# A change to a kernel

A Trainium2 kernel in Tile for eight cores. Each change is traced through the code before it is run; then its result is given, and at the end why.

## The inputs

From the reference program:

~~~python
kernel_name = 'mk_adaln_ffn_d1_seqx_r4_23ee62'
~~~

The reference program's inputs, by name, type and shape, before any split over the cores:

~~~text
x: bfloat16 [2, 1024, 256]
cond_256: bfloat16 [2, 64]
L0_cond_q_right: bfloat16 [4, 64]
L0_cond_spectral_gate: bfloat16 [1, 1, 1, 64]
L0_ffn_Wr: bfloat16 [8, 256]
L0_ffn_W1: bfloat16 [8, 256, 1024]
L0_ffn_b1: bfloat16 [8, 1024]
L0_ffn_W2: bfloat16 [8, 1024, 256]
L0_ffn_b2: bfloat16 [8, 256]
~~~

## The kernel

This version passes the check below.

~~~python
import numpy as np
import concourse.bass as bass
import concourse.tile as tile
from concourse import mybir
from concourse.libnrt import (
    PhysicalAddress,
    get_dma_mask_from_physical,
    logical_to_physical_core_id,
)
BF = mybir.dt.bfloat16
F32 = mybir.dt.float32
ALU = mybir.AluOpType
ACTF = mybir.ActivationFunctionType
AX = mybir.AxisListType
ET = mybir.EngineType
GROUPS = [list(range(8))]
EPS = 1e-8
E7 = 7
def input_shard_spec():
    return {"x": ("core_a", ("core_b", "hbm"), None)}
def _sign_table():
    s = np.array([[0, -1, -1, -1], [1, 0, -1, 1], [1, 1, 0, -1], [1, -1, 1, 0]], float)
    r = np.zeros((4, 4, 4))
    which = [[0, 1, 2, 3], [1, 0, 3, 2], [2, 3, 0, 1], [3, 2, 1, 0]]
    sign = [[1, -1, -1, -1], [1, 1, 1, -1], [1, -1, 1, 1], [1, 1, -1, 1]]
    conj = [1, -1, -1, -1]
    for i in range(4):
        for j in range(4):
            n = which[i][j]
            r[i, j, n] = sign[i][j] * conj[n]
    both = np.stack([r, np.einsum("im,mjn->ijn", s, r)])
    tab = np.zeros((2, 2, 2, 4, 4))
    for jj in range(2):
        for k in range(2):
            tab[jj, :, k] = both[:, :, 2 * k + jj, :]
    return tab
def _constants():
    import ml_dtypes
    tab = _sign_table().reshape(2, 2, 2, 2, 2, 4)
    return tab.transpose(5, 0, 1, 3, 2, 4).reshape(4, 32).astype(ml_dtypes.bfloat16)
def kernel(tc, ins, outs):
    nc = tc.nc
    x, cond, qr, gate = ins["x"], ins["cond_256"], ins["L0_cond_q_right"], ins["L0_cond_spectral_gate"]
    wr, w1, b1, w2, b2 = (ins["L0_ffn_" + n] for n in ("Wr", "W1", "b1", "W2", "b2"))
    consts = nc.inline_tensor(_constants(), name="consts")
    out_v = outs[0][:, :, :].flatten().rearrange("(r p i f) -> p r i f", r=8, p=128, i=2)
    engines = {ET.PE, ET.Activation, ET.DVE, ET.Pool, ET.SP}
    flat = "p a b -> p (a b)"
    with (
        tc.sbuf_pool(name="sb", bufs=1) as sb,
        tc.psum_pool(name="ps", bufs=1) as ps,
        tc.manual_schedule(engines=engines),
    ):
        banks = [ps.tile([128, 512], F32, name=f"bank{n}") for n in range(8)]
        y = [banks[i][:, 0:256] for i in range(2)]
        hbank = [[banks[2 + p][:, 256 * i : 256 * i + 256] for p in range(4)] for i in range(2)]
        sgn, acol, rcol, acol2 = banks[7][:, 0:16], banks[7][:, 16:18], banks[6][:, 0:4], banks[6][:, 4:6]
        rot_ps = [[banks[o][:, 0:128], banks[6 + o][:, 0:128]] for o in range(2)]
        lps, tps = [banks[i][:, 256:264] for i in range(2)], banks[7][:, 256:272]
        wz = sb.tile([128, 256], BF, name="wz")
        nc.vector.memset(wz[:], 0.0)
        ident = sb.tile([128, 128], BF, name="ident")
        nc.vector.memset(ident[:], 1.0)
        nc.scalar.preload_act_table(ACTF.Gelu)
        xt = sb.tile([128, 2, 256], BF, name="xt")
        nc.sync.dma_start(xt[:], x[:, :, :].flatten().rearrange("(p i d) -> p i d", p=128, i=2))
        r4 = sb.tile([4, 64], BF, name="r4")
        nc.scalar.dma_start(r4[:], qr[:, :])
        a2 = sb.tile([2, 64], BF, name="a2")
        nc.sync.dma_start(a2[:], cond[:, :])
        tab = sb.tile([4, 32], BF, name="tab")
        nc.gpsimd.dma_start(tab[:], consts[:, :])
        b1r = sb.tile([128, 128], BF, name="b1r")
        nc.vector.memset(b1r[:], 0.0)
        nc.gpsimd.dma_start(b1r[0:8, :], b1[E7, :].rearrange("(k p) -> k p", k=8))
        nc.gpsimd.affine_select(ident[:], ident[:], [[-1, 128]], ALU.is_equal, 0.0, base=0, channel_multiplier=1)
        wrr = sb.tile([128, 256], BF, name="wrr")
        nc.vector.memset(wrr[:], 0.0)
        nc.gpsimd.dma_start(wrr[0:8, :], wr[:, :])
        gcol = sb.tile([128, 1], BF, name="gcol")
        with nc.allow_non_contiguous_dma(reason="a column"):
            nc.scalar.dma_start(gcol[:], gate[0, 0, :, :].rearrange("n c -> c n")[None, :, :].broadcast_to([2, 64, 1]))
        w1t = sb.tile([128, 2, 1024], BF, name="w1t")
        w1v = w1[E7, :, :].rearrange("(k p) f -> p k f", k=2)
        nc.sync.dma_start(w1t[:, :, 0:512], w1v[:, :, 0:512])
        nc.sync.dma_start(w1t[:, :, 512:1024], w1v[:, :, 512:1024])
        w2t = sb.tile([128, 8, 256], BF, name="w2t")
        w2v = w2[E7, :, :].rearrange("(k p) d -> p k d", k=8)
        nc.sync.dma_start(w2t[:, 0:4], w2v[:, 0:4])
        nc.sync.dma_start(w2t[:, 4:8], w2v[:, 4:8])
        b2b = sb.tile([128, 256], BF, name="b2b")
        nc.sync.dma_start(b2b[:], b2[E7 : E7 + 1, :].broadcast_to([128, 256]))
        mhalf = sb.tile([128, 2], F32, name="mhalf")
        nc.gpsimd.memset(mhalf[:], -0.5)
        mask = sb.tile([128, 64], BF, name="mask")
        nc.vector.tensor_tensor(mask[:], ident[:, 0:64], ident[:, 64:128], ALU.add)
        row0 = sb.tile([128, 128], BF, name="row0")
        nc.vector.memset(row0[:], 0.0)
        nc.vector.memset(row0[0:1, :], 1.0)
        def warm(n):
            for _ in range(n):
                nc.tensor.matmul(banks[5][:, 0:256], wz[:, 0:128], wz[:], start=True, stop=True)
        def transpose_x(i, k):
            nc.tensor.matmul(
                y[k][:, 128 * i : 128 * i + 128], xt[:, i, 128 * k : 128 * k + 128], ident[:], start=True, stop=True
            )
        def bias(i, p):
            nc.tensor.matmul(
                hbank[i][p].rearrange("p (f t) -> p f t", f=2),
                b1r[:],
                ident[:, 2 * p : 2 * p + 2, None].broadcast_to([128, 2, 128]),
                start=(i == 0),
                stop=False,
                skip_group_check=True,
            )
        warm(9)
        transpose_x(0, 0)
        transpose_x(1, 0)
        halves = [slice(64 * jj, 64 * jj + 64) for jj in range(2)]
        for jj, half in enumerate(halves):
            nc.tensor.matmul(sgn[half], r4[:], tab[:, 16 * jj : 16 * jj + 16], start=True, stop=True)
            nc.tensor.matmul(rcol[half], r4[:], ident[0:4, 0:4], start=True, stop=True)
        for jj, half in enumerate(halves):
            nc.tensor.matmul(acol[half], a2[:], ident[0:2, 0:2], start=True, stop=True)
            nc.tensor.matmul(acol2[half], a2[:], ident[0:2, 0:2], start=True, stop=True)
        transpose_x(0, 1)
        transpose_x(1, 1)
        bias(0, 0)
        bias(0, 1)
        bias(0, 2)
        bias(0, 3)
        m0 = sb.tile([128, 8], F32, name="m0")
        m = sb.tile([128, 8], BF, name="m")
        sq = sb.tile([128, 6], F32, name="sq")
        nrm = sb.tile([128, 2], F32, name="nrm")
        n2 = sb.tile([128, 2], F32, name="n2")
        rs = sb.tile([128, 2], F32, name="rs")
        s = sb.tile([128, 1], F32, name="s")
        nc.scalar.activation(sq[:, 0:4], rcol, ACTF.Square, accum_out=nrm[:, 0:1])
        nc.scalar.activation(sq[:, 4:6], acol2, ACTF.Square, accum_out=nrm[:, 1:2])
        nc.vector.tensor_scalar(m0[:], sgn[:, 0:8], acol[:, 0:1], None, ALU.mult)
        nc.vector.scalar_tensor_tensor(m[:], sgn[:, 8:16], acol[:, 1:2], m0[:], ALU.mult, ALU.add)
        nc.vector.tensor_scalar(n2[:], nrm[:], EPS, None, ALU.add)
        nc.gpsimd.tensor_tensor(rs[:], n2[:], mhalf[:], ALU.pow)
        xT = sb.tile([128, 2, 256], BF, name="xT")
        nc.scalar.copy(xT[:, 0], y[0])
        nc.scalar.copy(xT[:, 1], y[1])
        rot = sb.tile([128, 2, 2, 2, 64], BF, name="rot")
        for o in range(2):
            nc.vector.tensor_tensor(
                rot[:, o].rearrange("p k i c -> p (k i) c"),
                mask[:, None, :].broadcast_to([128, 4, 64]),
                m[:, 4 * o : 4 * o + 4, None].broadcast_to([128, 4, 64]),
                ALU.mult,
            )
        nc.vector.tensor_scalar(s[:], gcol[:], rs[:, 0:1], rs[:, 1:2], ALU.mult, ALU.mult)
        xr = sb.tile([128, 2, 256], BF, name="xr")
        wrT = sb.tile([128, 2, 8], BF, name="wrT")
        def rotate(o, i):
            cols = slice(128 * i, 128 * i + 128)
            for k in range(2):
                nc.tensor.matmul(
                    rot_ps[o][i], rot[:, o, k].rearrange(flat), xT[:, k, cols], start=(k == 0), stop=(k == 1)
                )
        rotate(0, 0)
        for k in range(2):
            nc.tensor.matmul(tps[:, 8 * k : 8 * k + 8], wrr[:, 128 * k : 128 * k + 128], ident[:, 0:8], start=True, stop=True)
        nc.scalar.mul(wrT[:], tps.rearrange("p (k e) -> p k e", k=2), 0.5)
        rotate(1, 0)
        rotate(0, 1)
        rotate(1, 1)
        for i in range(2):
            cols = slice(128 * i, 128 * i + 128)
            nc.scalar.mul(xr[:, 0, cols], rot_ps[0][i], s[:])
        nc.vector.tensor_scalar(xr[:, 1, 0:128], rot_ps[1][0], s[:], None, ALU.mult)
        bias(1, 0)
        bias(1, 1)
        bias(1, 2)
        hT = sb.tile([128, 2, 8, 128], BF, name="hT")
        def first(i, p):
            for f in range(2):
                for k in range(2):
                    nc.tensor.matmul(
                        hbank[i][p][:, 128 * f : 128 * f + 128],
                        w1t[:, k, 256 * p + 128 * f : 256 * p + 128 * f + 128],
                        xr[:, k, 128 * i : 128 * i + 128],
                        start=False,
                        stop=(k == 1 and f == 1),
                        skip_group_check=True,
                    )
        def act(i, p):
            nc.scalar.activation(
                hT[:, i, 2 * p : 2 * p + 2, :].rearrange(flat), hbank[i][p], ACTF.Gelu
            )
        def second(i, p):
            for f in range(2 * p, 2 * p + 2):
                nc.tensor.matmul(y[i], hT[:, i, f, :], w2t[:, f, :], start=(f == 0), stop=(f == 7))
        def logits(i):
            for k in range(2):
                nc.tensor.matmul(lps[i], xr[:, k, 128 * i : 128 * i + 128], wrT[:, k, :], start=(k == 0), stop=(k == 1))
        mx = sb.tile([128, 2], F32, name="mx")
        u = sb.tile([128, 2, 8], F32, name="u")
        v = sb.tile([128, 2, 8], F32, name="v")
        e = sb.tile([128, 2, 8], F32, name="e")
        se = sb.tile([128, 2], F32, name="se")
        p7 = sb.tile([128, 2], F32, name="p7")
        xb = sb.tile([128, 256], F32, name="xb")
        yo = [sb.tile([128, 256], BF, name=f"yo{i}") for i in range(2)]
        def largest(i):
            nc.vector.tensor_reduce(mx[:, i : i + 1], lps[i], AX.X, ALU.max)
        def tanh(i):
            nc.scalar.activation(u[:, i], lps[i], ACTF.Tanh, scale=-1.0, bias=mx[:, i : i + 1])
        def invert(i):
            nc.vector.tensor_scalar(v[:, i], u[:, i], 1.0, None, ALU.add)
            nc.vector.reciprocal(v[:, i], v[:, i])
        def prob(i):
            one = slice(i, i + 1)
            nc.vector.tensor_scalar(e[:, i], v[:, i], 1.0, -4.0, ALU.mult, ALU.add, accum_out=se[:, one])
            nc.vector.reciprocal(se[:, one], se[:, one])
            nc.vector.scalar_tensor_tensor(p7[:, one], v[:, i, E7 : E7 + 1], -0.5, se[:, one], ALU.add, ALU.mult)
        def finish(i, base):
            nc.vector.scalar_tensor_tensor(yo[i][:], y[i], p7[:, i : i + 1], base, ALU.mult, ALU.add)
        logits(0)
        largest(0)
        for p in range(4):
            first(0, p)
            act(0, p)
            if p == 0:
                tanh(0)
                nc.vector.tensor_scalar(xr[:, 1, 128:256], rot_ps[1][1], s[:], None, ALU.mult)
                invert(0)
        second(0, 0)
        logits(1)
        largest(1)
        tanh(1)
        prob(0)
        first(1, 0)
        act(1, 0)
        nc.tensor.matmul(y[0], row0[:], b2b[:], start=False, stop=False)
        for p in range(1, 4):
            second(0, p)
        invert(1)
        finish(0, xt[:, 0, :])
        prob(1)
        nc.vector.scalar_tensor_tensor(xb[:], b2b[:], p7[:, 1:2], xt[:, 1, :], ALU.mult, ALU.add)
        bias(1, 3)
        for p in range(1, 4):
            first(1, p)
            act(1, p)
        for p in range(4):
            second(1, p)
        finish(1, xb[:])
        groups = [[(0,), (1, 2, 3), (4, 5, 6, 7)], [(0,), (1, 2, 3), (4, 5), (6, 7)]]
        remote = [(i, ranks) for i in range(2) for ranks in groups[i][1:]]
        got = [sb.tile([128, len(ranks), 256], BF, name=f"got{n}") for n, (_, ranks) in enumerate(remote)]
        with tc.collective(replica_groups=GROUPS, shared_outs=[t[:] for t in got], sems=len(got)) as cc:
            masks = _masks()
            for arm in tc.SwitchCoreId([ET.Pool], n=256):
                rank = arm.logical % 8
                if rank == 0:
                    cc.wait_entry_barrier(synchronizes=[])
                    for sem, t, (_, ranks) in zip(cc.sems, got, remote):
                        cc.wait_inc(sem, sum(bin(masks[r]).count("1") for r in ranks), acquire=[t[:]])
                else:
                    dst = PhysicalAddress.from_phys(
                        logical_to_physical_core_id(arm.logical - rank, arm.node_id_4, trn_type="TRN2"),
                        node_id=arm.node_id_4,
                    )
                    for sem, t, (i, ranks) in zip(cc.sems, got, remote):
                        if rank in ranks:
                            cc.remote_dma(
                                t[:, ranks.index(rank), :],
                                yo[i][:],
                                remote_sem=sem,
                                pid=dst.pnc,
                                routing_id=dst.rid,
                                dma_engine_mask=masks[rank],
                            )
        for arm in tc.SwitchCoreId([ET.SP], n=256):
            if arm.logical % 8 == 0:
                for i in range(2):
                    nc.sync.dma_start(out_v[:, 0, i, :], yo[i][:])
                    for t, (j, ranks) in zip(got, remote):
                        if i == j:
                            nc.sync.dma_start(out_v[:, ranks[0] : ranks[-1] + 1, i, :], t[:])
def _masks():
    masks = []
    for r in range(8):
        m = 0xFFFF
        for node in range(4):
            for lg in range(0, 128, 8):
                ps = logical_to_physical_core_id(lg + r, node, trn_type="TRN2")
                pd = logical_to_physical_core_id(lg, node, trn_type="TRN2")
                m &= get_dma_mask_from_physical(ps, pd)
        masks.append(m)
    return masks
~~~

## The check

Each version is built for the chip and then run in the instruction-level simulator with its race detector on. The run must end, and the outputs must be finite and agree with the reference within bounds. A version can fail by a data race, a semaphore race, a deadlock, NaN or inf, wrong values, a read of memory that it has not written, or a refusal by the build. The simulator fills memory that was never written with NaN and refuses most reads of bytes that still belong to an earlier tile. Tile gives a tile its slot at its first write; tiles of one tag take their slots in the order in which the code first writes them, while other ready work may be reordered; a deadlock over slots is found when the kernel is built.

## Change 1, to the kernel above

~~~diff
--- before.py
+++ after.py
@@ -56,7 +56,7 @@
         hbank = [[banks[2 + p][:, 256 * i : 256 * i + 256] for p in range(4)] for i in range(2)]
         sgn, acol, rcol, acol2 = banks[7][:, 0:16], banks[7][:, 16:18], banks[6][:, 0:4], banks[6][:, 4:6]
         rot_ps = [[banks[o][:, 0:128], banks[6 + o][:, 0:128]] for o in range(2)]
-        lps, tps = [banks[i][:, 256:264] for i in range(2)], banks[7][:, 256:272]
+        lps, tps = [banks[6 + i][:, 384:392] for i in range(2)], banks[7][:, 256:272]
         wz = sb.tile([128, 256], BF, name="wz")
         nc.vector.memset(wz[:], 0.0)
         ident = sb.tile([128, 128], BF, name="ident")
@@ -90,13 +90,8 @@
         nc.sync.dma_start(w2t[:, 4:8], w2v[:, 4:8])
         b2b = sb.tile([128, 256], BF, name="b2b")
         nc.sync.dma_start(b2b[:], b2[E7 : E7 + 1, :].broadcast_to([128, 256]))
-        mhalf = sb.tile([128, 2], F32, name="mhalf")
-        nc.gpsimd.memset(mhalf[:], -0.5)
         mask = sb.tile([128, 64], BF, name="mask")
         nc.vector.tensor_tensor(mask[:], ident[:, 0:64], ident[:, 64:128], ALU.add)
-        row0 = sb.tile([128, 128], BF, name="row0")
-        nc.vector.memset(row0[:], 0.0)
-        nc.vector.memset(row0[0:1, :], 1.0)
         def warm(n):
             for _ in range(n):
                 nc.tensor.matmul(banks[5][:, 0:256], wz[:, 0:128], wz[:], start=True, stop=True)
@@ -119,9 +114,9 @@
         halves = [slice(64 * jj, 64 * jj + 64) for jj in range(2)]
         for jj, half in enumerate(halves):
             nc.tensor.matmul(sgn[half], r4[:], tab[:, 16 * jj : 16 * jj + 16], start=True, stop=True)
+            nc.tensor.matmul(acol[half], a2[:], ident[0:2, 0:2], start=True, stop=True)
+        for jj, half in enumerate(halves):
             nc.tensor.matmul(rcol[half], r4[:], ident[0:4, 0:4], start=True, stop=True)
-        for jj, half in enumerate(halves):
-            nc.tensor.matmul(acol[half], a2[:], ident[0:2, 0:2], start=True, stop=True)
             nc.tensor.matmul(acol2[half], a2[:], ident[0:2, 0:2], start=True, stop=True)
         transpose_x(0, 1)
         transpose_x(1, 1)
@@ -133,17 +128,15 @@
         m = sb.tile([128, 8], BF, name="m")
         sq = sb.tile([128, 6], F32, name="sq")
         nrm = sb.tile([128, 2], F32, name="nrm")
-        n2 = sb.tile([128, 2], F32, name="n2")
         rs = sb.tile([128, 2], F32, name="rs")
         s = sb.tile([128, 1], F32, name="s")
+        xT = sb.tile([128, 2, 256], BF, name="xT")
+        nc.scalar.copy(xT[:, 0], y[0])
         nc.scalar.activation(sq[:, 0:4], rcol, ACTF.Square, accum_out=nrm[:, 0:1])
         nc.scalar.activation(sq[:, 4:6], acol2, ACTF.Square, accum_out=nrm[:, 1:2])
         nc.vector.tensor_scalar(m0[:], sgn[:, 0:8], acol[:, 0:1], None, ALU.mult)
         nc.vector.scalar_tensor_tensor(m[:], sgn[:, 8:16], acol[:, 1:2], m0[:], ALU.mult, ALU.add)
-        nc.vector.tensor_scalar(n2[:], nrm[:], EPS, None, ALU.add)
-        nc.gpsimd.tensor_tensor(rs[:], n2[:], mhalf[:], ALU.pow)
-        xT = sb.tile([128, 2, 256], BF, name="xT")
-        nc.scalar.copy(xT[:, 0], y[0])
+        nc.gpsimd.tensor_scalar(rs[:], nrm[:], EPS, -0.5, ALU.add, ALU.pow)
         nc.scalar.copy(xT[:, 1], y[1])
         rot = sb.tile([128, 2, 2, 2, 64], BF, name="rot")
         for o in range(2):
@@ -175,7 +168,6 @@
         nc.vector.tensor_scalar(xr[:, 1, 0:128], rot_ps[1][0], s[:], None, ALU.mult)
         bias(1, 0)
         bias(1, 1)
-        bias(1, 2)
         hT = sb.tile([128, 2, 8, 128], BF, name="hT")
         def first(i, p):
             for f in range(2):
@@ -204,7 +196,7 @@
         e = sb.tile([128, 2, 8], F32, name="e")
         se = sb.tile([128, 2], F32, name="se")
         p7 = sb.tile([128, 2], F32, name="p7")
-        xb = sb.tile([128, 256], F32, name="xb")
+        xb = sb.tile([128, 2, 256], F32, name="xb")
         yo = [sb.tile([128, 256], BF, name=f"yo{i}") for i in range(2)]
         def largest(i):
             nc.vector.tensor_reduce(mx[:, i : i + 1], lps[i], AX.X, ALU.max)
@@ -218,8 +210,10 @@
             nc.vector.tensor_scalar(e[:, i], v[:, i], 1.0, -4.0, ALU.mult, ALU.add, accum_out=se[:, one])
             nc.vector.reciprocal(se[:, one], se[:, one])
             nc.vector.scalar_tensor_tensor(p7[:, one], v[:, i, E7 : E7 + 1], -0.5, se[:, one], ALU.add, ALU.mult)
-        def finish(i, base):
-            nc.vector.scalar_tensor_tensor(yo[i][:], y[i], p7[:, i : i + 1], base, ALU.mult, ALU.add)
+        def base(i):
+            nc.vector.scalar_tensor_tensor(xb[:, i], b2b[:], p7[:, i : i + 1], xt[:, i, :], ALU.mult, ALU.add)
+        def finish(i):
+            nc.vector.scalar_tensor_tensor(yo[i][:], y[i], p7[:, i : i + 1], xb[:, i], ALU.mult, ALU.add)
         logits(0)
         largest(0)
         for p in range(4):
@@ -229,27 +223,29 @@
                 tanh(0)
                 nc.vector.tensor_scalar(xr[:, 1, 128:256], rot_ps[1][1], s[:], None, ALU.mult)
                 invert(0)
+        prob(0)
+        base(0)
         second(0, 0)
         logits(1)
         largest(1)
         tanh(1)
-        prob(0)
         first(1, 0)
         act(1, 0)
-        nc.tensor.matmul(y[0], row0[:], b2b[:], start=False, stop=False)
-        for p in range(1, 4):
-            second(0, p)
+        second(0, 1)
+        bias(1, 2)
+        second(0, 2)
+        bias(1, 3)
+        second(0, 3)
         invert(1)
-        finish(0, xt[:, 0, :])
+        finish(0)
         prob(1)
-        nc.vector.scalar_tensor_tensor(xb[:], b2b[:], p7[:, 1:2], xt[:, 1, :], ALU.mult, ALU.add)
-        bias(1, 3)
+        base(1)
         for p in range(1, 4):
             first(1, p)
             act(1, p)
         for p in range(4):
             second(1, p)
-        finish(1, xb[:])
+        finish(1)
         groups = [[(0,), (1, 2, 3), (4, 5, 6, 7)], [(0,), (1, 2, 3), (4, 5), (6, 7)]]
         remote = [(i, ranks) for i in range(2) for ranks in groups[i][1:]]
         got = [sb.tile([128, len(ranks), 256], BF, name=f"got{n}") for n, (_, ranks) in enumerate(remote)]
~~~

### Trace

1. Hunks in the diff's order.
- `lps` moves from banks 0/1 columns 256:264 to banks 6/7 columns 384:392.
- `mhalf` and `row0` go, with their memsets.
- The small matmuls regroup: `sgn` with `acol` (bank 7), then `rcol` with `acol2` (bank 6).
- `n2` goes. `xT` and its first copy move ahead of the Square activations. `rs` comes from one Pool `tensor_scalar`.
- `bias(1, 2)` leaves the early block.
- `xb` grows to [128, 2, 256] F32. `base(i)` is new, and `finish` loses an argument.
- The tail runs `prob(0)`, `base(0)` earlier, drops the `row0` matmul, and puts `bias(1, 2)` and `bias(1, 3)` between the calls of `second(0, ·)`.

2. Columns of banks 6 and 7. Bank 6 holds `rcol` 0:4, `acol2` 4:6, `rot_ps[0][1]` 0:128, and now `lps[0]` 384:392. Bank 7 holds `sgn` 0:16, `acol` 16:18, `rot_ps[1][1]` 0:128, `tps` 256:272, and now `lps[1]` 384:392. 384 lies above 128 and 272, and 392 is below 512. No bytes overlap.

3. Does the `start=True` of `logits(0)` harm a group open in bank 6? The Trainium skill (PSUM page) says such a matmul clears the bits of the whole 2 KiB bank over its quadrants, and not the data. The last group there is `rotate(0, 1)`, ended by `stop=(k == 1)` earlier on PE. Its result is read by `nc.scalar.mul(xr[:, 0, cols], rot_ps[0][i], s[:])` with i=1, traced before `logits(0)`. Nothing later accumulates into columns 0:128. Inside the logits, k=0 clears and overwrites, and k=1 adds to set bits.

4. Bank 7 for `logits(1)`: `rotate(1, 1)` closed earlier, and its reader `nc.vector.tensor_scalar(xr[:, 1, 128:256], rot_ps[1][1], ...)` stands at p == 0. `logits(1)` reads that very `xr` slice, so it follows the read by data. `tps` was read into `wrT` before, and `logits` reads `wrT`.

5. Could two engines meet in bank 6 or 7? `largest(0)` on DVE writes `mx`, which `tanh(0)` takes as its bias, so those two reads of bank 6 are ordered. In bank 7, DVE reads `rot_ps[1][1]`, then PE writes the logits, then DVE and ACT read in the same chain. Tile also orders any same-bank pair of two engines within a tensor, and each bank is one tile. The file writes no semaphores for these instructions, so that tracking serves every bank here.

6. The regrouped matmuls. For jj=0, 1, `sgn[half]` and `acol[half]` each write with `start=True, stop=True`. The second clears bits and leaves the data of the first. Both halves of all four destinations are still written: partitions 0:64 and 64:128 for `sgn`, `acol`, `rcol`, `acol2`. The Square activations and the `m0`/`m` instructions read those 128 partitions after both loops in program order. `a2` and `ident` are loaded or selected earlier than the loops.

7. ACT order. `nc.scalar.copy(xT[:, 0], y[0])` needs `transpose_x(0, 0)` and `transpose_x(1, 0)`, both issued before the small matmuls; no cycle with PE. `xT` is created before its first write. `rotate(0, 0)` overwrites bank 0 only after both `xT` copies, since its k=0 and k=1 matmuls read both, and it waits for the reader of `y[0]`. The move changes no dependency direction.

8. The new Pool instruction: `nc.gpsimd.tensor_scalar(rs[:], nrm[:], EPS, -0.5, ALU.add, ALU.pow)`. Its operands are F32 in SBUF, so the PSUM ban for Pool is not touched. It computes (nrm + 1e-8)^-0.5, the old pair's value. `nrm` columns 0 and 1 are written by the two `accum_out` outputs, on ACT, before it in program order. Pool already ran `ALU.pow`, and the immediates replace `mhalf`. The Trainium skill does not list the ops permitted for this exact form, so a small doubt stays on the build. `rs` is read by DVE for `s`, a cross-engine edge that Tile makes.

9. Do removed names survive anywhere? `n2` was used only in the two replaced lines, `mhalf` only in the old pow, `row0` only in the dropped matmul. `base` as a function does not clash with the keyword `base=0` of `affine_select`. No stale read follows.

10. Value check of b2. Before, y[0] gained row0.T @ b2b, which is b2 on every row, and `finish` gave (h W2 + b2)·p7 + x. Now `base(0)` forms b2·p7 + x, and `finish(0)` forms y·p7 + that. The results agree up to rounding; the base is F32, while b2 and x remain the same bf16 values. Token half 1 already used this form. The two would differ if the `row0` matmul stayed; the diff deletes it.

11. Is `p7[:, 0:1]` ready for `base(0)`? `prob(0)` follows `invert(0)`, called at p == 0 inside the loop, and immediately precedes `base(0)`. `tanh(0)` needs `mx` and `lps[0]`, from `largest(0)` and `logits(0)`. `b2b` and `xt` come by DMA. On DVE, `prob(0)` and `base(0)` now precede `largest(1)`, but neither depends on PE work later than `first(0, 0)`. No wait cycle.

12. The y[0] group. `second(0, 0)` starts with f=0, then f=1; `second(0, 1)` takes f=2,3; `(0, 2)` f=4,5; `(0, 3)` f=6,7 with stop. Between them PE writes bank 7 (`logits(1)`), bank 2 (`first(1, 0)`), bank 4 (`bias(1, 2)`) and bank 5 (`bias(1, 3)`). None touches bank 0, so its bits stay set and all eight terms add. Earlier `logits(0)` shared bank 0; that sharing is gone.

13. The moved biases. `bias(0, 2)` clears bank 4 with `start=True` and sets bits for columns 0:256. `first(0, p)` uses start False in 0:256. Hence columns 256:512 of bank 4 have clear bits when `bias(1, 2)` arrives with `start=(i == 0)` False: it overwrites. `first(1, 2)` then adds. For p=3 bank 5 had `warm` at 0:256, then `bias(0, 3)` cleared it; `bias(1, 3)` overwrites 256:512 likewise. `first(1, p)` for p=1,2,3 stands after both, and `bias(1, 1)` remains early.

14. Might `bias(1, 2)` meet ACT still reading `hbank[0][2]` in bank 4? `act(0, 2)` precedes it in trace order and shares the tile of bank 4, so PE waits for that read. `second(0, 2)` needs `act(0, 2)` anyway; ACT does not wait on `bias(1, 2)` before finishing it. Bank 5 with `act(0, 3)` is alike.

15. `xb` indexing: `xb[:, i]` is [128, 256], matching `y[i]`, `b2b`, `xt[:, i, :]`. `base(0)` writes half 0, `base(1)` half 1, each before its `finish`. Each `finish` has one PSUM tensor, `y[i]`, and a [128, 1] pointer scalar in SBUF, within the one-PSUM-input limit. SBUF grows by 1 KiB per partition for `xb`, less the removed tiles.

16. The collective, masks and output DMAs are untouched; `yo[0]` and `yo[1]` are each still written once before them.

17. Weighing. No fault was found. The riskiest new access is `lps` in banks shared with `rot_ps[·][1]`; it closes on the stopped rotation groups and on `logits` reading the `xr` that consumed them. The residual doubts are the builder's view of the Pool `tensor_scalar` with pow and an unseen group check. The forecast is a pass.

Verdict before the run: it passes the check (chance of passing: 90 in 100).

### Result

The version was refused by the build.

~~~text
AssertionError: tensor_scalar on nc.gpsimd: op0=add and op1=pow must each be one of bypass, add, subtract, mult, max, min, is_equal, is_gt, is_ge, is_le, is_lt, the Pool engine's TENSOR_SCALAR op set (neuron-cc: NCC_IXCG966 "Instruction engine check failed (Pool)"; a bit-vector op pair is a Vector-engine-only form there, NCC_IBIR766). not_equal and the bit-vector ops run on nc.vector.tensor_scalar; divide, pow, mod and abs_max on neither engine's tensor_scalar
~~~

## Trying a fix

Step 8 met this line but let it through with a doubt about the build. The message settles it: in `nc.gpsimd.tensor_scalar(rs[:], nrm[:], EPS, -0.5, ALU.add, ALU.pow)`, op0=add is in the Pool set of eleven ops and op1=pow is not. The message also rules out pow in the `tensor_scalar` of the Vector engine, so moving the line to `nc.vector` would not help. The earlier Pool pow that step 8 leans on was a `tensor_tensor`, another instruction, with `mhalf` as its exponent tensor. This repair supplies (nrm + EPS) to the power -0.5 with the power taken in that form. It uses a filled exponent tile and a tile for the sum, so `mhalf` and `n2` come back with the add on DVE, the form that passed. Every other `tensor_scalar` printed is on `nc.vector` with mult or add, so no other place has the slip.

~~~diff
--- before.py
+++ after.py
@@ -91,4 +91,6 @@
         b2b = sb.tile([128, 256], BF, name="b2b")
         nc.sync.dma_start(b2b[:], b2[E7 : E7 + 1, :].broadcast_to([128, 256]))
+        mhalf = sb.tile([128, 2], F32, name="mhalf")
+        nc.gpsimd.memset(mhalf[:], -0.5)
         mask = sb.tile([128, 64], BF, name="mask")
         nc.vector.tensor_tensor(mask[:], ident[:, 0:64], ident[:, 64:128], ALU.add)
@@ -129,4 +131,5 @@
         sq = sb.tile([128, 6], F32, name="sq")
         nrm = sb.tile([128, 2], F32, name="nrm")
+        n2 = sb.tile([128, 2], F32, name="n2")
         rs = sb.tile([128, 2], F32, name="rs")
         s = sb.tile([128, 1], F32, name="s")
@@ -137,5 +140,6 @@
         nc.vector.tensor_scalar(m0[:], sgn[:, 0:8], acol[:, 0:1], None, ALU.mult)
         nc.vector.scalar_tensor_tensor(m[:], sgn[:, 8:16], acol[:, 1:2], m0[:], ALU.mult, ALU.add)
-        nc.gpsimd.tensor_scalar(rs[:], nrm[:], EPS, -0.5, ALU.add, ALU.pow)
+        nc.vector.tensor_scalar(n2[:], nrm[:], EPS, None, ALU.add)
+        nc.gpsimd.tensor_tensor(rs[:], n2[:], mhalf[:], ALU.pow)
         nc.scalar.copy(xT[:, 1], y[1])
         rot = sb.tile([128, 2, 2, 2, 64], BF, name="rot")
~~~

The refused op pair is gone, and the three restored instructions stood in the version that passed. DVE waits for `nrm` from ACT, and ACT waits only for early PE work, so the moved `xT` copy makes no cycle. Two small tiles add little SBUF. The remaining risk is a second fault hidden by the build error, in the moved `lps`, the regrouped matmuls or the late biases; their bits, columns and readers check out, so a pass is likely. Chance of passing: 92 in 100.

The patched version passed the check.

The run confirms that the build accepts the restored pair and that the rest of the change passes with it; the patched version was not run on a chip. The patch cures the fault. It gives up the single Pool instruction and the removal of `mhalf`, `n2` and the DVE add. The add may not have needed DVE, since the message lists add for Pool, but no run tried that. No other printed place needs mending.

## Why change 1 failed

The builder checks each op of a Pool `tensor_scalar` against a list for that instruction on that engine. The rule comes from the message. Before the change the power stood in a Pool `tensor_tensor`, a different form with the exponent in a tile, and the sum was a Vector `tensor_scalar` with a single op; that protected both lines.

On a chip. The build refuses this version, so no program exists and nothing reaches a chip.

The trace in hindsight. Step 8 went wrong. It wrote that "Pool already ran `ALU.pow`, and the immediates replace `mhalf`", carrying permission from one instruction form over to another. Step 17 then called this a residual doubt and forecast a pass, which the verdict put at 90. The printed code held a warning: the passing kernel paid for a separate Vector add, a `mhalf` tile and a memset around the power, although it used a two-op `tensor_scalar` with immediates elsewhere, as in `prob`. That hints at a restriction without proving the list.

Step 17 also named `lps` as the riskiest access; the new engine form was riskier. The patched version keeps the moved `lps` and passed.

Four smaller slips had no part in the refusal. Step 2's "No bytes overlap" holds for the new `lps` columns but not for all the columns it lists: `rot_ps[0][1]` and `rot_ps[1][1]` reuse the columns of `rcol`, `acol2`, `sgn` and `acol`, as they did before the change. Step 4's order by data covers only the k=1 matmul of `logits(1)`; the k=0 matmul, which writes bank 7 first, reads `xr[:, 0, 128:256]`, so its order after the DVE read rests on the tracking named in step 5. Step 7 says that `rotate(0, 0)` overwrites bank 0 only after both `xT` copies, but its k=0 matmul reads only `xT[:, 0]`; the first copy, the reader of `y[0]`, is the one that matters there. Step 17 says that both `logits` read the `xr` that consumed the rotations sharing their bank, but `logits(0)` reads only tokens 0:128 of `xr`, which came from `rot_ps[0][0]` and `rot_ps[1][0]` in banks 0 and 1. The reader of `rot_ps[0][1]` in bank 6 writes `xr[:, 0, 128:256]`, so the order of `logits(0)` after that read also rests on the tracking named in step 5.

To carry over. When a change moves an ALU op into another instruction form or onto another engine, as here from a Pool `tensor_tensor` into a Pool `tensor_scalar` with immediates, check each op against what the builder allows for that form on that engine; the builder allows `pow` in `tensor_scalar` on neither Pool nor Vector.
